# A change to a kernel

A Trainium2 kernel in Tile for eight cores. Each change is traced through the code before it is run; then its result is given, and at the end why.

## The inputs

From the reference program:

~~~python
kernel_name = 'mk_seq_preln_d1_jaxref_r4_e393f2'
~~~

The reference program's inputs, by name, type and shape, before any split over the cores:

~~~text
L0_attn_x: bfloat16 [32, 512, 256]
L0_attn_W_dq: bfloat16 [64, 256]
L0_attn_W_uq: bfloat16 [256, 64]
L0_attn_W_dkv: bfloat16 [64, 256]
L0_attn_W_uk: bfloat16 [256, 64]
L0_attn_W_uv: bfloat16 [256, 64]
L0_attn_W_o: bfloat16 [256, 256]
L0_ffn_weight: bfloat16 [256, 256]
L0_ffn_aux_weight1: bfloat16 [256, 256]
L0_ffn_aux_weight2: bfloat16 [256, 256]
L0_ffn_bias: bfloat16 [256]
~~~

## The kernel

This version passes the check below.

~~~python
from collections import defaultdict
from contextlib import ExitStack
from concourse import mybir
from concourse.kernels.custom_comms.operand import get_peer_info
from concourse.libnrt import PhysicalAddress, logical_to_physical_core_id
dt = mybir.dt
ALU = mybir.AluOpType
AF = mybir.ActivationFunctionType
AX = mybir.AxisListType
F16, F32, BF16 = dt.float16, dt.float32, dt.bfloat16
NB, T, C, NH, HD, KVL = 4, 512, 256, 16, 16, 64
NEG = -60000.0
EPS = 1e-5
def input_shard_spec():
    return {"L0_attn_x": (("core_a", "core_b", "hbm"), None, None)}
LAG = 10
NG = 6
NQ = 4 * NB
def kernel(tc, ins, outs):
    with ExitStack() as es:
        body(tc, ins, outs, es)
def to_rank0(arm):
    base = arm.logical - arm.logical % 8
    return get_peer_info(arm.pa, PhysicalAddress.from_phys(logical_to_physical_core_id(base, arm.node_id_4),
                                                           node_id=arm.node_id_4))
def body(tc, ins, outs, es):
    nc = tc.nc
    out = outs[0]
    x = ins["L0_attn_x"]
    ET = mybir.EngineType
    cst = es.enter_context(tc.sbuf_pool(name="cst", bufs=1))
    per = es.enter_context(tc.sbuf_pool(name="per", bufs=1))
    wk = es.enter_context(tc.sbuf_pool(name="wk", bufs=2))
    ptp = es.enter_context(tc.sbuf_pool(name="pt", bufs=5))
    psc = es.enter_context(tc.psum_pool(name="psc", bufs=2))
    pst = es.enter_context(tc.psum_pool(name="pst", bufs=4))
    es.enter_context(tc.manual_schedule(engines={ET.PE, ET.Activation, ET.DVE, ET.Pool, ET.SP}))
    def pm(shape, dtype, name):
        return pst.tile(shape, dtype, name=name, tag="b")
    xs = per.tile([128, NB, 4, C], BF16, name="xs")
    def load_x(b, js=range(4), eng=nc.sync):
        eng.dma_start(out=xs[:, b, js[0]:js[-1] + 1],
                      in_=x[b].rearrange("(j p) c -> p j c", p=128)[:, js[0]:js[-1] + 1])
    def load2(name, key, eng=nc.sync, copies=1):
        ap = ins[key].rearrange("(k p) m -> p k m", p=128)
        m = ap.shape[2]
        t = cst.tile([128, 2, copies * m], BF16, name=name)
        for i in range(copies):
            eng.dma_start(out=t[:, :, i * m:(i + 1) * m], in_=ap)
        return t
    load_x(0, range(0, 2))
    wuq = load2("wuq", "L0_attn_W_uq", nc.scalar)
    load_x(0, range(2, 4))
    wc = cst.tile([128, C], BF16, name="wc")
    nc.scalar.dma_start(out=wc[0:64], in_=ins["L0_attn_W_dq"][:, :])
    wuk = load2("wuk", "L0_attn_W_uk", nc.sync, 2)
    nc.scalar.dma_start(out=wc[64:128], in_=ins["L0_attn_W_dkv"][:, :])
    warm = cst.tile([128, 1], F32, name="warm")
    nc.vector.memset(warm[:], 0.0)
    nc.scalar.activation(out=warm[:], in_=warm[:], func=AF.Exp)
    onesb = cst.tile([128, 128], BF16, name="onesb")
    nc.vector.memset(onesb[:], 1.0)
    onesf = cst.tile([128, 512], F16, name="onesf")
    nc.vector.memset(onesf[:, 0:128], 1.0)
    nc.vector.memset(onesf[0:32, 128:512], 1.0)
    zer = cst.tile([32, 32], F16, name="zer")
    nc.vector.memset(zer[:], 0.0)
    mhalf = cst.tile([128, 4], F32, name="mhalf")
    nc.vector.memset(mhalf[:], -0.5)
    bsel = cst.tile([128, 128], BF16, name="bsel")
    nc.vector.memset(bsel[:], 0.0)
    nc.vector.memset(bsel[0:1, :], 1.0)
    biast = cst.tile([128, C], BF16, name="biast")
    nc.vector.memset(biast[:], 0.0)
    biasb = cst.tile([128, C], BF16, name="biasb")
    cmean = cst.tile([128, 128], F16, name="cmean")
    nc.vector.memset(cmean[:], 1.0 / C)
    def select(out, in_, pattern, base, cm, op, fill):
        nc.gpsimd.affine_select(out=out, in_=in_, pattern=pattern, base=base, channel_multiplier=cm,
                                compare_op=op, fill=fill)
    identb = cst.tile([128, 128], BF16, name="identb")
    select(identb[:], onesb[:], [[1, 128]], 0, -1, ALU.is_equal, 0.0)
    ident = cst.tile([128, 128], F16, name="ident")
    select(ident[:], onesf[:, 0:128], [[1, 128]], 0, -1, ALU.is_equal, 0.0)
    codes = cst.tile([128, 2, 544], F16, name="codes")
    sel = codes[:, 0, 0:512].rearrange("p (i t) -> p i t", i=4)
    tri = codes[:, 0, 512:544]
    selT = codes[:, 1, 0:512].rearrange("p (i t) -> p i t", i=4)
    triT = codes[:, 1, 512:544]
    BIG = 1024
    def fine_codes():
        one = onesf[0:32].rearrange("p (i t) -> p i t", i=4)
        select(sel[0:32], one, [[-32, 4], [1, 128]], 1, -1, ALU.is_equal, 0.0)
        select(sel[0:32], sel[0:32], [[-32, 4], [1, 128]], 1, BIG, ALU.is_ge, 1.0)
        select(tri[0:32], zer[:], [[-1, 32]], -1, 1, ALU.is_ge, NEG)
    def fine_codes_t():
        one = onesf[0:32].rearrange("p (i t) -> p i t", i=4)
        select(selT[0:32], one, [[-32, 4], [1, 128]], -1, -1, ALU.is_equal, 0.0)
        select(selT[0:32], selT[0:32], [[32, 4], [-1, 128]], 32 + 31 * BIG, -BIG, ALU.is_ge, 1.0)
        select(triT[0:32], zer[:], [[1, 32]], -1, -1, ALU.is_ge, NEG)
    def spread_codes(h):
        for r in range(1, 4):
            nc.sync.dma_start(out=codes[32 * r:32 * r + 32, h], in_=codes[0:32, h])
    fine_codes()
    spread_codes(0)
    onesk = cst.tile([128, 1], F32, name="onesk")
    nc.vector.tensor_reduce(out=onesk[:], in_=ident[:, 16:128:32], axis=AX.X, op=ALU.add)
    qPs = [per.tile([128, 4, T], F16, name=f"qP{u}") for u in range(2)]
    kPs = [per.tile([128, 4, T], F16, name=f"kP{u}") for u in range(2)]
    wcT = cst.tile([128, 2, 128], F16, name="wcT")
    WP = cst.tile([128, 4, 128], F16, name="WP")
    nc.vector.memset(WP[:].bitcast(F32), 0.0)
    G = cst.tile([64, 128], F16, name="G")
    veff = cst.tile([128, C], F16, name="veff")
    WF = cst.tile([128, 2, C], F16, name="WF")
    def heads_of(ps):
        return WP[ps].rearrange("p g (r d) -> p (g r) d", d=32)[:, :, 0:16]
    def transp2(src, dst):
        p = pm([128, 2, 2, 128], BF16, "tp")
        for a in range(2):
            for k in range(2):
                nc.tensor.transpose(p[:, a, k], src[:, k, a * 128:(a + 1) * 128], identb[:])
        nc.scalar.copy(out=dst[:], in_=p[:].rearrange("p a k m -> p a (k m)"))
    def contract(lhs, rhs, n=C):
        p = pm([lhs.shape[2], n], F32, "wp")
        for k in range(2):
            nc.tensor.matmul(p[:], lhsT=lhs[:, k], rhs=rhs[:, k], start=(k == 0), stop=(k == 1))
        return p
    def full(lhs, rhs):
        p = pm([128, 2, C], F32, "wp")
        for m in range(2):
            for k in range(2):
                nc.tensor.matmul(p[:, m], lhsT=lhs[:, k, m * 128:(m + 1) * 128], rhs=rhs[:, k],
                                 start=(k == 0), stop=(k == 1))
        return p
    def ln_stats(src, j, mv, nm):
        st = wk.tile([128, 6], F32, name="st" + nm)
        nc.vector.bn_stats(out=st[:], in_=src[:, j])
        nc.vector.bn_aggr(out=mv[:, j], in_=st[:])
    def ln_rstd(mv, nm, js=slice(0, 4), rs=None):
        if rs is None:
            rs = wk.tile([128, 4], F32, name="rs" + nm)
        nc.vector.tensor_scalar(out=rs[:, js], in0=mv[:, js, 1], scalar1=EPS, scalar2=None, op0=ALU.add)
        nc.gpsimd.tensor_tensor(out=rs[:, js], in0=rs[:, js], in1=mhalf[:, js], op=ALU.pow)
        return rs
    def ln_apply(eng, xn, src, j, mv, rs):
        eng.tensor_scalar(out=xn[:, j], in0=src[:, j], scalar1=mv[:, j, 0:1],
                          scalar2=rs[:, j:j + 1], op0=ALU.subtract, op1=ALU.mult)
    def ln_transpose(xn, xnT, copy, js=range(4)):
        n = len(js) * 128
        pT = pm([128, 2, n], F16, "xT")
        for i, j in enumerate(js):
            for k in range(2):
                nc.tensor.transpose(pT[:, k, i * 128:(i + 1) * 128], xn[:, j, k * 128:(k + 1) * 128], ident[:])
        copy(out=xnT[:, :, js[0] * 128:js[0] * 128 + n], in_=pT[:])
    state = {}
    def a_alloc(b):
        state[b] = dict(
            qP=qPs[b % 2], kP=kPs[b % 2],
            mv=wk.tile([128, 4, 2], F32, name="mv1"),
            xn=wk.tile([128, 4, C], F16, name="xn1"),
            xnT=wk.tile([128, 2, T], F16, name="xnT1"),
            cT=wk.tile([128, T], F16, name="cT"),
            V=wk.tile([128, 4, NH, 17], F16, name="V", bufs=3),
            x2=wk.tile([128, 4, C], F16, name="x2", bufs=3),
        )
        nc.gpsimd.memset(state[b]["V"][:, :, :, 16:17], 1.0)
        return state[b]
    def a_latent(b, copy, ts=slice(0, T)):
        s = state[b]
        n = ts.stop - ts.start
        p = pm([128, n], F32, "pj")
        for k in range(2):
            nc.tensor.matmul(p[:], lhsT=wcT[:, k], rhs=s["xnT"][:, k, ts], start=(k == 0), stop=(k == 1))
        copy(out=s["cT"][:, ts], in_=p[:])
    def a_heads(b, g, q_copy):
        s = state[b]
        ps = [pm([128, T], F32, "pj") for _ in range(2)]
        for i, p in enumerate(ps):
            rows = slice(64 * i, 64 * i + 64)
            nc.tensor.matmul(p[:], lhsT=WP[rows, g], rhs=s["cT"][rows], start=True, stop=True,
                             tile_position=(64 * i, 0))
        q_copy(out=s["qP"][:, g], in_=ps[0][:])
        nc.scalar.activation(out=s["kP"][:, g], in_=ps[1][:], func=AF.Identity, bias=onesk[:])
    def a_v(b, s2):
        s = state[b]
        p = pm([128, 2, C], F32, "pj")
        for i in range(2):
            st = 2 * s2 + i
            nc.tensor.matmul(p[:, i], lhsT=s["cT"][64:128, st * 128:(st + 1) * 128], rhs=veff[64:128],
                             start=True, stop=True, tile_position=(64, 0))
        nc.scalar.copy(out=s["V"][:, 2 * s2:2 * s2 + 2, :, 0:16], in_=p[:].rearrange("p s (h d) -> p s h d", h=NH))
    def score(p, b, r, g, j):
        qP, kP = state[b]["qP"], state[b]["kP"]
        rs = slice(32 * r, 32 * r + 32)
        kr = rs
        yield lambda: nc.tensor.matmul(p[:], lhsT=qP[kr, g, j * 128:(j + 1) * 128], rhs=kP[kr, g, 0:(j + 1) * 128],
                                       start=True, stop=False, tile_position=(32 * r, 0))
        for i in range(4):
            c0 = j * 128 + 32 * i
            yield lambda i=i, c0=c0: nc.tensor.matmul(p[:, c0:c0 + 32], lhsT=sel[rs, i], rhs=tri[rs],
                                                      start=False, stop=(i == 3), tile_position=(32 * r, 0))
    def reduce_max(out, in_):
        nc.vector.tensor_reduce(out=out, in_=in_, axis=AX.X, op=ALU.max, negate=True)
    def b_unit(n, k, nM):
        b, g = divmod(n, 4)
        p = psc.tile([128, 2, T], F32, name="sc")
        if k < 4:
            j, r0 = 3 - k // 2, 2 * (k % 2)
            w = 128 * (j + 1)
            ls = [list(score(p[:, h, 0:w], b, r0 + h, g, j)) for h in range(2)]
            return ls, lambda: reduce_max(nM[:, r0:r0 + 2, j], p[:, :, 0:w])
        r0 = 2 * (k % 2)
        ls = [list(score(p[:, h, 0:256], b, r0 + h, g, 1)) + list(score(p[:, h, 256:384], b, r0 + h, g, 0))
              for h in range(2)]
        def fin():
            reduce_max(nM[:, r0:r0 + 2, 1], p[:, :, 0:256])
            reduce_max(nM[:, r0:r0 + 2, 0], p[:, :, 256:384])
        return ls, fin
    def b_finish(n, nM):
        b, g = divmod(n, 4)
        pT = pm([16, 128], F16, "mT")
        nc.tensor.transpose(pT[:], nM[:].rearrange("p r j -> p (r j)"), ident[:])
        mT = wk.tile([16, 128], F16, name="mTs")
        nc.scalar.copy(out=mT[:], in_=pT[:])
        for r in range(4):
            nc.sync.dma_start(out=state[b]["qP"][32 * r + 16:32 * r + 17, g, :].rearrange("p (j t) -> p j t", j=4),
                              in_=mT[4 * r:4 * r + 4, :])
    UNITS = (((0, 0),), ((1, 0), (3, 384)), ((2, 0),))
    def score_t(p, b, unit, r, g):
        qP, kP = state[b]["qP"], state[b]["kP"]
        rs = slice(32 * r, 32 * r + 32)
        kr = rs
        for i, off in unit:
            w = T - i * 128
            yield lambda i=i, off=off, w=w: nc.tensor.matmul(
                p[:, off:off + w], lhsT=kP[kr, g, i * 128:(i + 1) * 128], rhs=qP[kr, g, i * 128:T],
                start=True, stop=False, tile_position=(32 * r, 0))
            for c in range(4):
                c0 = off + 32 * c
                yield lambda c=c, c0=c0: nc.tensor.matmul(
                    p[:, c0:c0 + 32], lhsT=selT[rs, c], rhs=triT[rs],
                    start=False, stop=(c == 3), tile_position=(32 * r, 0))
    def c_pair(n, ui, rr, heads, wide):
        b, g = divmod(n, 4)
        unit = UNITS[ui]
        tot = unit[-1][1] + T - unit[-1][0] * 128
        e = ptp.tile([128, 2, tot], F16, name=f"e{ui}")
        if wide:
            pp = psc.tile([128, 2, T], F32, name="sc")
            ps = [pp[:, 0], pp[:, 1]]
        else:
            ps = [pm([128, T], F32, "st")[:] for _ in range(2)]
        for h, r in enumerate(rr):
            for i, off in unit:
                heads[r][i] = (e[:, h], off)
        def fin():
            if wide:
                nc.scalar.activation(out=e[:], in_=pp[:, :, 0:tot], func=AF.Exp)
            else:
                for h in range(2):
                    nc.scalar.activation(out=e[:, h], in_=ps[h][:, 0:tot], func=AF.Exp)
        return [list(score_t(ps[h], b, unit, r, g)) for h, r in enumerate(rr)], fin
    def pv(n, heads, po, rr, js=range(4)):
        b, g = divmod(n, 4)
        V = state[b]["V"]
        for j in js:
            for r in rr:
                for i in range(j + 1):
                    e, off = heads[r][i]
                    c0 = off + (j - i) * 128
                    nc.tensor.matmul(po[:, j - js[0], r, :], lhsT=e[:, c0:c0 + 128], rhs=V[:, i, 4 * g + r, :],
                                     start=(i == 0), stop=(i == j))
    def pv_out(n, po, eng, js=range(4)):
        b, g = divmod(n, 4)
        gs = slice(64 * g, 64 * g + 64)
        jj = slice(js[0], js[-1] + 1)
        m = len(js)
        rec = wk.tile([128, m, 4, 1], F32, name=f"rec{m}")
        nc.vector.reciprocal(out=rec[:], in_=po[:, :, :, 16:17])
        y = wk.tile([128, m, 64], F32, name=f"y{m}")
        nc.vector.tensor_tensor(out=y[:].rearrange("p j (h d) -> p j h d", h=4),
                                in0=po[:, :, :, 0:16], in1=rec[:].broadcast_to([128, m, 4, 16]), op=ALU.mult)
        eng.tensor_tensor(out=state[b]["x2"][:, jj, gs], in0=y[:], in1=xs[:, b, jj, gs], op=ALU.add)
    def d_alloc(b):
        state[b].update(
            mv2=wk.tile([128, 4, 2], F32, name="mv2"),
            xn2=wk.tile([128, 4, C], F16, name="xn2"),
            xnT2=wk.tile([128, 2, T], F16, name="xnT2"),
            th=wk.tile([128, 4, C], F16, name="th"),
            ob=per.tile([128, 4, C], BF16, name=f"ob{b}"),
        )
    def d_ffn(b, s2, eng):
        s = state[b]
        p = pm([128, 2, C], F32, "pj")
        for i in range(2):
            j = 2 * s2 + i
            for k in range(2):
                nc.tensor.matmul(p[:, i], lhsT=s["xnT2"][:, k, j * 128:(j + 1) * 128], rhs=WF[:, k],
                                 start=(k == 0), stop=False)
            nc.tensor.matmul(p[:, i], lhsT=bsel[:], rhs=biast[:], start=False, stop=True)
        sl = slice(2 * s2, 2 * s2 + 2)
        nc.scalar.activation(out=s["th"][:, sl], in_=p[:], func=AF.Tanh)
        eng.tensor_tensor(out=s["ob"][:, sl], in0=s["th"][:, sl], in1=s["x2"][:, sl], op=ALU.add)
    PIECES = [(b, (0, 1, 2, 3)) for b in range(NB - 1)] + [(NB - 1, (0, 1)), (NB - 1, (2, 3))]
    land = [per.tile([128, 7, len(js) * C], BF16, name=f"land{i}") for i, (b, js) in enumerate(PIECES)]
    cc = es.enter_context(tc.collective(replica_groups=[list(range(8))], shared_outs=[t[:] for t in land],
                                        sems=len(PIECES)))
    def mine(i):
        b, js = PIECES[i]
        return state[b]["ob"][:, js[0]:js[-1] + 1]
    def send(i):
        for arm in tc.SwitchCoreId([ET.Pool], n=128):
            rank = arm.logical % 8
            if rank:
                to = to_rank0(arm)
                cc.remote_dma(land[i][:, rank - 1], mine(i).rearrange("p j c -> p (j c)"), remote_sem=cc.sems[i],
                              pid=to.peer_pid, routing_id=to.peer_routing_id, dma_engine_mask=to.peer_dma_mask)
            else:
                cc.wait_entry_barrier(synchronizes=[land[i][:]])
                total = 0
                for r in range(1, 8):
                    peer = PhysicalAddress.from_phys(logical_to_physical_core_id(arm.logical + r, arm.node_id_4),
                                                     node_id=arm.node_id_4)
                    total += bin(get_peer_info(peer, arm.pa).peer_dma_mask).count("1")
                cc.wait_inc(cc.sems[i], total, acquire=[land[i][:]])
    def store(i):
        b, js = PIECES[i]
        for arm in tc.SwitchCoreId([ET.SP], n=128):
            if arm.logical % 8 == 0:
                for r in range(8):
                    nc.sync.dma_start(
                        out=out[NB * r + b].rearrange("(j p) c -> p j c", p=128)[:, js[0]:js[-1] + 1],
                        in_=land[i][:, r - 1].rearrange("p (j c) -> p j c", j=len(js)) if r else mine(i))
    s0 = a_alloc(0)
    p = pm([128, 2, 128], BF16, "tp")
    for k in range(2):
        nc.tensor.transpose(p[:, k], wc[:, k * 128:(k + 1) * 128], identb[:])
    nc.scalar.copy(out=wcT[:], in_=p[:])
    p = pm([64, 2, 128], BF16, "tp")
    for k in range(2):
        nc.tensor.transpose(p[:, k], wuq[:, k], identb[:])
    nc.scalar.mul(out=heads_of(slice(0, 64)), in_=p[:].rearrange("p k (h d) -> p (k h) d", d=16), mul=0.25)
    p = contract(wuq, wuk, 128)
    nc.scalar.copy(out=G[:], in_=p[:])
    p = pm([128, C], F32, "wp")
    nc.tensor.matmul(p[:], lhsT=G[:], rhs=wc[0:64], start=True, stop=True)
    nc.scalar.copy(out=heads_of(slice(64, 128)), in_=p[64:128].rearrange("p (h d) -> p h d", d=16))
    rs = None
    for js in (range(0, 2), range(2, 4)):
        for j in js:
            ln_stats(xs[:, 0], j, s0["mv"], "1")
        rs = ln_rstd(s0["mv"], "1", slice(js[0], js[-1] + 1), rs)
        if js[0]:
            for jj in range(2):
                ln_apply(nc.vector, s0["xn"], xs[:, 0], jj, s0["mv"], rs)
    for j in (2, 3):
        ln_apply(nc.vector, s0["xn"], xs[:, 0], j, s0["mv"], rs)
    fine_codes_t()
    spread_codes(1)
    for h in range(2):
        ln_transpose(s0["xn"], s0["xnT"], nc.vector.tensor_copy, range(2 * h, 2 * h + 2))
        a_latent(0, nc.scalar.copy, slice(256 * h, 256 * h + 256))
    a_heads(0, 0, nc.vector.tensor_copy)
    wuv = load2("wuv", "L0_attn_W_uv", nc.sync, 2)
    wo = load2("wo", "L0_attn_W_o")
    load_x(1)
    w1 = load2("w1", "L0_ffn_weight")
    w2 = load2("w2", "L0_ffn_aux_weight1")
    w3 = load2("w3", "L0_ffn_aux_weight2")
    bias = ins["L0_ffn_bias"].rearrange("(o c) -> o c", o=1)
    nc.sync.dma_start(out=biast[0:1, :], in_=bias)
    nc.sync.dma_start(out=biasb[:], in_=bias.broadcast_to([128, C]))
    load_x(2)
    load_x(3)
    fill = defaultdict(list)
    def at(g, fn):
        fill[g].append(fn)
    woT = cst.tile([128, 2, C], BF16, name="woT")
    w1T = cst.tile([128, 2, C], BF16, name="w1T")
    W12T = cst.tile([128, 2, C], F16, name="W12T")
    def fold(dst, mk, rows=slice(0, 128)):
        p = mk()
        nc.scalar.copy(out=dst[rows], in_=p[rows])
    def center_wf():
        p = pm([128, C], F32, "wp")
        for k in range(2):
            nc.tensor.matmul(p[:], lhsT=cmean[:], rhs=WF0[:, k], start=(k == 0), stop=(k == 1))
        for k in range(2):
            nc.vector.tensor_tensor(out=WF[:, k], in0=WF0[:, k], in1=p[:], op=ALU.subtract)
    WF0 = cst.tile([128, 2, C], F16, name="WF0")
    at(1, lambda: a_heads(0, 1, nc.scalar.copy))
    at(7, lambda: a_heads(0, 2, nc.scalar.copy))
    at(13, lambda: a_heads(0, 3, nc.scalar.copy))
    at(3, lambda: transp2(wo, woT))
    at(5, lambda: fold(veff, lambda: contract(wuv, woT), slice(64, 128)))
    at(8, lambda: a_v(0, 0))
    at(9, lambda: a_v(0, 1))
    at(18, lambda: transp2(w1, w1T))
    at(20, lambda: fold(W12T, lambda: full(w2, w1T)))
    at(21, lambda: fold(WF0, lambda: full(W12T, w3)))
    at(27, center_wf)
    for b in range(1, NB):
        g0 = 24 * (b - 1)
        at(g0 + 2, lambda b=b: a_alloc(b))
        for j in range(4):
            at(g0 + 2 + j, lambda b=b, j=j: ln_stats(xs[:, b], j, state[b]["mv"], "1"))
        at(g0 + 5, lambda b=b: state[b].update(rs=ln_rstd(state[b]["mv"], "1")))
        for j in range(4):
            at(g0 + 5, lambda b=b, j=j: ln_apply(nc.gpsimd, state[b]["xn"], xs[:, b], j, state[b]["mv"],
                                                 state[b]["rs"]))
        at(g0 + 15, lambda b=b: ln_transpose(state[b]["xn"], state[b]["xnT"], nc.scalar.copy))
        at(g0 + 16, lambda b=b: a_latent(b, nc.scalar.copy))
        for g in range(4):
            at(g0 + 20 + 6 * g, lambda b=b, g=g: a_heads(b, g, nc.scalar.copy))
        for s2 in range(2):
            at(g0 + 33 + s2, lambda b=b, s2=s2: a_v(b, s2))
    for b in range(NB - 1):
        g0 = 24 * (b + 1) + LAG + 2
        at(g0, lambda b=b: d_alloc(b))
        for j in range(4):
            at(g0 + 1 + j, lambda b=b, j=j: ln_stats(state[b]["x2"], j, state[b]["mv2"], "2"))
        at(g0 + 4, lambda b=b: state[b].update(rs2=ln_rstd(state[b]["mv2"], "2")))
        for j in range(4):
            at(g0 + 4, lambda b=b, j=j: ln_apply(nc.gpsimd, state[b]["xn2"], state[b]["x2"], j, state[b]["mv2"],
                                                 state[b]["rs2"]))
        at(g0 + 9, lambda b=b: ln_transpose(state[b]["xn2"], state[b]["xnT2"], nc.scalar.copy))
        for s2 in range(2):
            at(g0 + 15 + s2, lambda b=b, s2=s2: d_ffn(b, s2, nc.gpsimd))
        at(g0 + 17, lambda b=b: send(b))
        at(min(g0 + 26, NG * NQ + LAG - 2), lambda b=b: store(b))
    nMs, heads = {}, {}
    pos = {}
    def pv_piece(n, half):
        if half == 0:
            pos[n] = pm([128, 4, 4, 17], F32, "po")
        pv(n, heads[n], pos[n], (2 * half, 2 * half + 1))
        if half == 1:
            pv_out(n, pos[n], nc.gpsimd)
    for n in range(NQ):
        at(NG * n + NG, lambda n=n: b_finish(n, nMs[n]))
        for half in range(2) if n < NQ - 1 else ():
            at(NG * n + LAG + NG + half, lambda n=n, half=half: pv_piece(n, half))
    for gi in range(NG * NQ + LAG):
        lists, fins = [], []
        if gi < NG * NQ:
            n, k = divmod(gi, NG)
            if k == 0:
                nMs[n] = wk.tile([128, 4, 4], F16, name="nM")
            ls, fin = b_unit(n, k, nMs[n])
            lists += ls
            fins.append(fin)
        ci = gi - LAG
        if 0 <= ci < NG * NQ:
            n, k = divmod(ci, NG)
            if k == 0:
                heads[n] = [{} for _ in range(4)]
            ls, fin = c_pair(n, k // 2, (2, 3) if k % 2 == 0 else (0, 1), heads[n], gi >= NG * NQ)
            lists += ls
            fins.append(fin)
        while any(lists):
            for l in lists:
                if l:
                    l.pop(0)()
        for fin in fins:
            fin()
        for fn in fill[gi]:
            fn()
    b = NB - 1
    s = state[b]
    d_alloc(b)
    hs = wk.tile([128, 4, C], F16, name="hs")
    pos = []
    for h in range(2):
        js = range(2 * h, 2 * h + 2)
        po = pm([128, 2, 4, 17], F32, "po")
        pv(NQ - 1, heads[NQ - 1], po, (2, 3, 0, 1), js)
        pos.append(po)
    rs2 = None
    for h in range(2):
        js = range(2 * h, 2 * h + 2)
        pv_out(NQ - 1, pos[h], nc.vector, js)
        ln_transpose(s["x2"], s["xnT2"], nc.scalar.copy, js)
        for j in js:
            ln_stats(s["x2"], j, s["mv2"], "2")
        rs2 = ln_rstd(s["mv2"], "2", slice(2 * h, 2 * h + 2), rs2)
    for h in range(2):
        js = range(2 * h, 2 * h + 2)
        p = pm([128, 2, C], F32, "pj")
        for i, j in enumerate(js):
            for k in range(2):
                nc.tensor.matmul(p[:, i], lhsT=s["xnT2"][:, k, j * 128:(j + 1) * 128], rhs=WF[:, k],
                                 start=(k == 0), stop=(k == 1))
        for i, j in enumerate(js):
            nc.vector.scalar_tensor_tensor(out=hs[:, j], in0=p[:, i], scalar=rs2[:, j:j + 1], in1=biasb[:],
                                           op0=ALU.mult, op1=ALU.add)
        sl = slice(2 * h, 2 * h + 2)
        nc.scalar.activation(out=s["th"][:, sl], in_=hs[:, sl], func=AF.Tanh)
        nc.vector.tensor_tensor(out=s["ob"][:, sl], in0=s["th"][:, sl], in1=s["x2"][:, sl], op=ALU.add)
        send(NB - 1 + h)
    for h in range(2):
        store(NB - 1 + h)
~~~

## The check

Each version is built for the chip and then run in the instruction-level simulator with its race detector on. The run must end, and the outputs must be finite and agree with the reference within bounds. A version can fail by a data race, a semaphore race, a deadlock, NaN or inf, wrong values, a read of memory that it has not written, or a refusal by the build. The simulator fills memory that was never written with NaN and refuses most reads of bytes that still belong to an earlier tile. Tile gives a tile its slot at its first write; tiles of one tag take their slots in the order in which the code first writes them, while other ready work may be reordered; a deadlock over slots is found when the kernel is built.

## Change 1, to the kernel above

~~~diff
--- before.py
+++ after.py
@@ -108,13 +108,15 @@
     qPs = [per.tile([128, 4, T], F16, name=f"qP{u}") for u in range(2)]
     kPs = [per.tile([128, 4, T], F16, name=f"kP{u}") for u in range(2)]
     wcT = cst.tile([128, 2, 128], F16, name="wcT")
-    WP = cst.tile([128, 4, 128], F16, name="WP")
+    WU = cst.tile([128, C], F16, name="WU")
+    WP = cst.tile([128, 128], F16, name="WP")
     nc.vector.memset(WP[:].bitcast(F32), 0.0)
     G = cst.tile([64, 128], F16, name="G")
     veff = cst.tile([128, C], F16, name="veff")
     WF = cst.tile([128, 2, C], F16, name="WF")
-    def heads_of(ps):
-        return WP[ps].rearrange("p g (r d) -> p (g r) d", d=32)[:, :, 0:16]
+    def pad_heads(ps):
+        nc.vector.tensor_copy(out=WP[ps].rearrange("p (r d) -> p r d", d=32)[:, :, 0:16],
+                              in_=WU[ps, 0:64].rearrange("p (r d) -> p r d", d=16))
     def transp2(src, dst):
         p = pm([128, 2, 2, 128], BF16, "tp")
         for a in range(2):
@@ -160,6 +162,7 @@
             mv=wk.tile([128, 4, 2], F32, name="mv1"),
             xn=wk.tile([128, 4, C], F16, name="xn1"),
             xnT=wk.tile([128, 2, T], F16, name="xnT1"),
+            u=wk.tile([128, 2, 2, T], F16, name="u"),
             cT=wk.tile([128, T], F16, name="cT"),
             V=wk.tile([128, 4, NH, 17], F16, name="V", bufs=3),
             x2=wk.tile([128, 4, C], F16, name="x2", bufs=3),
@@ -173,15 +176,30 @@
         for k in range(2):
             nc.tensor.matmul(p[:], lhsT=wcT[:, k], rhs=s["xnT"][:, k, ts], start=(k == 0), stop=(k == 1))
         copy(out=s["cT"][:, ts], in_=p[:])
-    def a_heads(b, g, q_copy):
+    def a_first(b):
         s = state[b]
         ps = [pm([128, T], F32, "pj") for _ in range(2)]
         for i, p in enumerate(ps):
             rows = slice(64 * i, 64 * i + 64)
-            nc.tensor.matmul(p[:], lhsT=WP[rows, g], rhs=s["cT"][rows], start=True, stop=True,
+            nc.tensor.matmul(p[:], lhsT=WP[rows], rhs=s["cT"][rows], start=True, stop=True,
                              tile_position=(64 * i, 0))
-        q_copy(out=s["qP"][:, g], in_=ps[0][:])
-        nc.scalar.activation(out=s["kP"][:, g], in_=ps[1][:], func=AF.Identity, bias=onesk[:])
+        nc.vector.tensor_copy(out=s["qP"][:, 0], in_=ps[0][:])
+        nc.scalar.activation(out=s["kP"][:, 0], in_=ps[1][:], func=AF.Identity, bias=onesk[:])
+    def a_heads(b, a):
+        s = state[b]
+        ps = [pm([128, T], F32, "pj") for _ in range(2)]
+        for i, p in enumerate(ps):
+            rows = slice(64 * i, 64 * i + 64)
+            nc.tensor.matmul(p[:], lhsT=WU[rows, a * 128:(a + 1) * 128], rhs=s["cT"][rows], start=True, stop=True,
+                             tile_position=(64 * i, 0))
+        for i, p in enumerate(ps):
+            nc.scalar.copy(out=s["u"][:, i, a], in_=p[:])
+    def a_place(b, i, q, slots=slice(0, 2), eng=nc.sync):
+        s = state[b]
+        dst = s["kP"] if i else s["qP"]
+        for r in (2, 3, 0, 1):
+            eng.dma_start(out=dst[32 * r:32 * r + 16, q:4:2][:, slots],
+                          in_=s["u"][64 * q + 16 * r:64 * q + 16 * r + 16, i, slots])
     def a_v(b, s2):
         s = state[b]
         p = pm([128, 2, C], F32, "pj")
@@ -193,7 +211,7 @@
     def score(p, b, r, g, j):
         qP, kP = state[b]["qP"], state[b]["kP"]
         rs = slice(32 * r, 32 * r + 32)
-        kr = rs
+        kr = slice(32 * r, 32 * r + 16)
         yield lambda: nc.tensor.matmul(p[:], lhsT=qP[kr, g, j * 128:(j + 1) * 128], rhs=kP[kr, g, 0:(j + 1) * 128],
                                        start=True, stop=False, tile_position=(32 * r, 0))
         for i in range(4):
@@ -223,43 +241,51 @@
         nc.tensor.transpose(pT[:], nM[:].rearrange("p r j -> p (r j)"), ident[:])
         mT = wk.tile([16, 128], F16, name="mTs")
         nc.scalar.copy(out=mT[:], in_=pT[:])
-        for r in range(4):
+        for r in (2, 3, 0, 1):
             nc.sync.dma_start(out=state[b]["qP"][32 * r + 16:32 * r + 17, g, :].rearrange("p (j t) -> p j t", j=4),
                               in_=mT[4 * r:4 * r + 4, :])
-    UNITS = (((0, 0),), ((1, 0), (3, 384)), ((2, 0),))
+    UNITS = (((0, 0, 512),), ((1, 128, 512), (3, 384, 512)), ((2, 256, 512),))
+    HALVES = (((0, 0, 256), (1, 128, 256)), ((0, 256, 512), (1, 256, 512)), ((2, 256, 512), (3, 384, 512)))
+    def units_of(n):
+        return HALVES if n == NQ - 1 else UNITS
     def score_t(p, b, unit, r, g):
         qP, kP = state[b]["qP"], state[b]["kP"]
         rs = slice(32 * r, 32 * r + 32)
-        kr = rs
-        for i, off in unit:
-            w = T - i * 128
-            yield lambda i=i, off=off, w=w: nc.tensor.matmul(
-                p[:, off:off + w], lhsT=kP[kr, g, i * 128:(i + 1) * 128], rhs=qP[kr, g, i * 128:T],
-                start=True, stop=False, tile_position=(32 * r, 0))
-            for c in range(4):
+        kr = slice(32 * r, 32 * r + 17)
+        off = 0
+        for i, t0, t1 in unit:
+            diag = t0 == 128 * i
+            yield lambda i=i, off=off, t0=t0, t1=t1, diag=diag: nc.tensor.matmul(
+                p[:, off:off + t1 - t0], lhsT=kP[kr, g, i * 128:(i + 1) * 128], rhs=qP[kr, g, t0:t1],
+                start=True, stop=not diag, tile_position=(32 * r, 0))
+            for c in range(4) if diag else ():
                 c0 = off + 32 * c
                 yield lambda c=c, c0=c0: nc.tensor.matmul(
                     p[:, c0:c0 + 32], lhsT=selT[rs, c], rhs=triT[rs],
                     start=False, stop=(c == 3), tile_position=(32 * r, 0))
+            off += t1 - t0
     def c_pair(n, ui, rr, heads, wide):
         b, g = divmod(n, 4)
-        unit = UNITS[ui]
-        tot = unit[-1][1] + T - unit[-1][0] * 128
-        e = ptp.tile([128, 2, tot], F16, name=f"e{ui}")
+        unit = units_of(n)[ui]
+        tot = sum(t1 - t0 for _, t0, t1 in unit)
+        e = ptp.tile([128, 2, 512], F16, name=f"e{ui}")
         if wide:
             pp = psc.tile([128, 2, T], F32, name="sc")
             ps = [pp[:, 0], pp[:, 1]]
         else:
             ps = [pm([128, T], F32, "st")[:] for _ in range(2)]
         for h, r in enumerate(rr):
-            for i, off in unit:
-                heads[r][i] = (e[:, h], off)
+            off = 0
+            for i, t0, t1 in unit:
+                for t in range(t0, t1, 128):
+                    heads[r][i, t // 128] = e[:, h, off:off + 128]
+                    off += 128
         def fin():
             if wide:
-                nc.scalar.activation(out=e[:], in_=pp[:, :, 0:tot], func=AF.Exp)
+                nc.scalar.activation(out=e[:, :, 0:tot], in_=pp[:, :, 0:tot], func=AF.Exp)
             else:
                 for h in range(2):
-                    nc.scalar.activation(out=e[:, h], in_=ps[h][:, 0:tot], func=AF.Exp)
+                    nc.scalar.activation(out=e[:, h, 0:tot], in_=ps[h][:, 0:tot], func=AF.Exp)
         return [list(score_t(ps[h], b, unit, r, g)) for h, r in enumerate(rr)], fin
     def pv(n, heads, po, rr, js=range(4)):
         b, g = divmod(n, 4)
@@ -267,9 +293,7 @@
         for j in js:
             for r in rr:
                 for i in range(j + 1):
-                    e, off = heads[r][i]
-                    c0 = off + (j - i) * 128
-                    nc.tensor.matmul(po[:, j - js[0], r, :], lhsT=e[:, c0:c0 + 128], rhs=V[:, i, 4 * g + r, :],
+                    nc.tensor.matmul(po[:, j - js[0], r, :], lhsT=heads[r][i, j], rhs=V[:, i, 4 * g + r, :],
                                      start=(i == 0), stop=(i == j))
     def pv_out(n, po, eng, js=range(4)):
         b, g = divmod(n, 4)
@@ -340,28 +364,29 @@
     p = pm([64, 2, 128], BF16, "tp")
     for k in range(2):
         nc.tensor.transpose(p[:, k], wuq[:, k], identb[:])
-    nc.scalar.mul(out=heads_of(slice(0, 64)), in_=p[:].rearrange("p k (h d) -> p (k h) d", d=16), mul=0.25)
+    nc.scalar.mul(out=WU[0:64], in_=p[:].rearrange("p k m -> p (k m)"), mul=0.25)
     p = contract(wuq, wuk, 128)
     nc.scalar.copy(out=G[:], in_=p[:])
-    p = pm([128, C], F32, "wp")
-    nc.tensor.matmul(p[:], lhsT=G[:], rhs=wc[0:64], start=True, stop=True)
-    nc.scalar.copy(out=heads_of(slice(64, 128)), in_=p[64:128].rearrange("p (h d) -> p h d", d=16))
     rs = None
     for js in (range(0, 2), range(2, 4)):
         for j in js:
             ln_stats(xs[:, 0], j, s0["mv"], "1")
         rs = ln_rstd(s0["mv"], "1", slice(js[0], js[-1] + 1), rs)
-        if js[0]:
-            for jj in range(2):
-                ln_apply(nc.vector, s0["xn"], xs[:, 0], jj, s0["mv"], rs)
-    for j in (2, 3):
+    for j in range(4):
         ln_apply(nc.vector, s0["xn"], xs[:, 0], j, s0["mv"], rs)
+    nc.gpsimd.memset(kPs[1][:], 1.0)
     fine_codes_t()
     spread_codes(1)
+    ln_transpose(s0["xn"], s0["xnT"], nc.scalar.copy, range(0, 2))
+    p = pm([128, C], F32, "wp")
+    nc.tensor.matmul(p[:], lhsT=G[:], rhs=wc[0:64], start=True, stop=True)
+    nc.scalar.copy(out=WU[64:128], in_=p[64:128])
+    ln_transpose(s0["xn"], s0["xnT"], nc.vector.tensor_copy, range(2, 4))
     for h in range(2):
-        ln_transpose(s0["xn"], s0["xnT"], nc.vector.tensor_copy, range(2 * h, 2 * h + 2))
         a_latent(0, nc.scalar.copy, slice(256 * h, 256 * h + 256))
-    a_heads(0, 0, nc.vector.tensor_copy)
+    pad_heads(slice(0, 64))
+    pad_heads(slice(64, 128))
+    a_first(0)
     wuv = load2("wuv", "L0_attn_W_uv", nc.sync, 2)
     wo = load2("wo", "L0_attn_W_o")
     load_x(1)
@@ -374,8 +399,11 @@
     load_x(2)
     load_x(3)
     fill = defaultdict(list)
-    def at(g, fn):
+    pe_fill = set()
+    def at(g, fn, pe=False):
         fill[g].append(fn)
+        if pe:
+            pe_fill.add(fn)
     woT = cst.tile([128, 2, C], BF16, name="woT")
     w1T = cst.tile([128, 2, C], BF16, name="w1T")
     W12T = cst.tile([128, 2, C], F16, name="W12T")
@@ -389,9 +417,13 @@
         for k in range(2):
             nc.vector.tensor_tensor(out=WF[:, k], in0=WF0[:, k], in1=p[:], op=ALU.subtract)
     WF0 = cst.tile([128, 2, C], F16, name="WF0")
-    at(1, lambda: a_heads(0, 1, nc.scalar.copy))
-    at(7, lambda: a_heads(0, 2, nc.scalar.copy))
-    at(13, lambda: a_heads(0, 3, nc.scalar.copy))
+    at(0, lambda: nc.gpsimd.memset(kPs[0][:, 1:4], 1.0))
+    at(0, lambda: a_heads(0, 0))
+    at(0, lambda: a_heads(0, 1))
+    at(0, lambda: a_place(0, 0, 1))
+    at(0, lambda: a_place(0, 1, 1, eng=nc.scalar))
+    at(1, lambda: a_place(0, 0, 0, slice(1, 2)))
+    at(1, lambda: a_place(0, 1, 0, slice(1, 2)))
     at(3, lambda: transp2(wo, woT))
     at(5, lambda: fold(veff, lambda: contract(wuv, woT), slice(64, 128)))
     at(8, lambda: a_v(0, 0))
@@ -409,12 +441,14 @@
         for j in range(4):
             at(g0 + 5, lambda b=b, j=j: ln_apply(nc.gpsimd, state[b]["xn"], xs[:, b], j, state[b]["mv"],
                                                  state[b]["rs"]))
-        at(g0 + 15, lambda b=b: ln_transpose(state[b]["xn"], state[b]["xnT"], nc.scalar.copy))
-        at(g0 + 16, lambda b=b: a_latent(b, nc.scalar.copy))
-        for g in range(4):
-            at(g0 + 20 + 6 * g, lambda b=b, g=g: a_heads(b, g, nc.scalar.copy))
+        at(g0 + 9, lambda b=b: ln_transpose(state[b]["xn"], state[b]["xnT"], nc.scalar.copy), True)
+        at(g0 + 10, lambda b=b: a_latent(b, nc.scalar.copy), True)
+        for a in range(2):
+            at(g0 + 12 + a, lambda b=b, a=a: a_heads(b, a), True)
+        for k, (q, i) in enumerate(((0, 0), (0, 1), (1, 0), (1, 1))):
+            at(g0 + (13, 15, 19, 21)[k], lambda b=b, q=q, i=i: a_place(b, i, q))
         for s2 in range(2):
-            at(g0 + 33 + s2, lambda b=b, s2=s2: a_v(b, s2))
+            at(g0 + 33 + s2, lambda b=b, s2=s2: a_v(b, s2), True)
     for b in range(NB - 1):
         g0 = 24 * (b + 1) + LAG + 2
         at(g0, lambda b=b: d_alloc(b))
@@ -424,11 +458,11 @@
         for j in range(4):
             at(g0 + 4, lambda b=b, j=j: ln_apply(nc.gpsimd, state[b]["xn2"], state[b]["x2"], j, state[b]["mv2"],
                                                  state[b]["rs2"]))
-        at(g0 + 9, lambda b=b: ln_transpose(state[b]["xn2"], state[b]["xnT2"], nc.scalar.copy))
+        at(g0 + 9, lambda b=b: ln_transpose(state[b]["xn2"], state[b]["xnT2"], nc.scalar.copy), True)
         for s2 in range(2):
-            at(g0 + 15 + s2, lambda b=b, s2=s2: d_ffn(b, s2, nc.gpsimd))
-        at(g0 + 17, lambda b=b: send(b))
-        at(min(g0 + 26, NG * NQ + LAG - 2), lambda b=b: store(b))
+            at(g0 + 11 + s2, lambda b=b, s2=s2: d_ffn(b, s2, nc.gpsimd), True)
+        at(g0 + 12, lambda b=b: send(b))
+        at(min(g0 + 20, NG * NQ + LAG - 2), lambda b=b: store(b))
     nMs, heads = {}, {}
     pos = {}
     def pv_piece(n, half):
@@ -440,7 +474,48 @@
     for n in range(NQ):
         at(NG * n + NG, lambda n=n: b_finish(n, nMs[n]))
         for half in range(2) if n < NQ - 1 else ():
-            at(NG * n + LAG + NG + half, lambda n=n, half=half: pv_piece(n, half))
+            at(NG * n + LAG + NG + half, lambda n=n, half=half: pv_piece(n, half), True)
+    bl = NB - 1
+    last = {}
+    def l_attend(h):
+        js = range(2 * h, 2 * h + 2)
+        po = pm([128, 2, 4, 17], F32, "po")
+        pv(NQ - 1, heads[NQ - 1], po, (2, 3, 0, 1), js)
+        pv_out(NQ - 1, po, nc.vector, js)
+        s = state[bl]
+        ln_transpose(s["x2"], s["xnT2"], nc.scalar.copy if h else nc.vector.tensor_copy, js)
+        quad_stats(3, js)
+        for j in js:
+            nc.vector.bn_aggr(out=s["mv2"][:, j], in_=last["st"][:, j].rearrange("p q s -> p (q s)"))
+        last["rs"] = ln_rstd(s["mv2"], "2", slice(2 * h, 2 * h + 2), last.get("rs"))
+    def l_ffn(h):
+        s = state[bl]
+        js = range(2 * h, 2 * h + 2)
+        p = pm([128, 2, C], F32, "pj")
+        for i, j in enumerate(js):
+            for k in range(2):
+                nc.tensor.matmul(p[:, i], lhsT=s["xnT2"][:, k, j * 128:(j + 1) * 128], rhs=WF[:, k],
+                                 start=(k == 0), stop=(k == 1))
+        for i, j in enumerate(js):
+            nc.vector.scalar_tensor_tensor(out=last["hs"][:, j], in0=p[:, i], scalar=last["rs"][:, j:j + 1],
+                                           in1=biasb[:], op0=ALU.mult, op1=ALU.add)
+        sl = slice(2 * h, 2 * h + 2)
+        nc.scalar.activation(out=s["th"][:, sl], in_=last["hs"][:, sl], func=AF.Tanh)
+        nc.vector.tensor_tensor(out=s["ob"][:, sl], in0=s["th"][:, sl], in1=s["x2"][:, sl], op=ALU.add)
+        send(NB - 1 + h)
+    def quad_stats(g, js):
+        for j in js:
+            nc.vector.bn_stats(out=last["st"][:, j, g], in_=state[bl]["x2"][:, j, 64 * g:64 * g + 64])
+    def l_alloc():
+        d_alloc(bl)
+        last["hs"] = wk.tile([128, 4, C], F16, name="hs")
+        last["st"] = wk.tile([128, 4, 4, 6], F32, name="st3")
+    end = NG * NQ + LAG
+    at(end - 16, l_alloc)
+    for g in range(3):
+        at(NG * (4 * bl + g) + LAG + NG + 3, lambda g=g: quad_stats(g, range(4)))
+    at(end - 4, lambda: l_attend(0))
+    at(end - 2, lambda: l_ffn(0))
     for gi in range(NG * NQ + LAG):
         lists, fins = [], []
         if gi < NG * NQ:
@@ -458,45 +533,17 @@
             ls, fin = c_pair(n, k // 2, (2, 3) if k % 2 == 0 else (0, 1), heads[n], gi >= NG * NQ)
             lists += ls
             fins.append(fin)
-        while any(lists):
-            for l in lists:
-                if l:
-                    l.pop(0)()
+        split = len(lists) == 4 and any(fn in pe_fill for fn in fill[gi - 1])
+        for part in ((lists[:2], lists[2:]) if split else (lists,)):
+            while any(part):
+                for l in part:
+                    if l:
+                        l.pop(0)()
         for fin in fins:
             fin()
         for fn in fill[gi]:
             fn()
-    b = NB - 1
-    s = state[b]
-    d_alloc(b)
-    hs = wk.tile([128, 4, C], F16, name="hs")
-    pos = []
-    for h in range(2):
-        js = range(2 * h, 2 * h + 2)
-        po = pm([128, 2, 4, 17], F32, "po")
-        pv(NQ - 1, heads[NQ - 1], po, (2, 3, 0, 1), js)
-        pos.append(po)
-    rs2 = None
-    for h in range(2):
-        js = range(2 * h, 2 * h + 2)
-        pv_out(NQ - 1, pos[h], nc.vector, js)
-        ln_transpose(s["x2"], s["xnT2"], nc.scalar.copy, js)
-        for j in js:
-            ln_stats(s["x2"], j, s["mv2"], "2")
-        rs2 = ln_rstd(s["mv2"], "2", slice(2 * h, 2 * h + 2), rs2)
-    for h in range(2):
-        js = range(2 * h, 2 * h + 2)
-        p = pm([128, 2, C], F32, "pj")
-        for i, j in enumerate(js):
-            for k in range(2):
-                nc.tensor.matmul(p[:, i], lhsT=s["xnT2"][:, k, j * 128:(j + 1) * 128], rhs=WF[:, k],
-                                 start=(k == 0), stop=(k == 1))
-        for i, j in enumerate(js):
-            nc.vector.scalar_tensor_tensor(out=hs[:, j], in0=p[:, i], scalar=rs2[:, j:j + 1], in1=biasb[:],
-                                           op0=ALU.mult, op1=ALU.add)
-        sl = slice(2 * h, 2 * h + 2)
-        nc.scalar.activation(out=s["th"][:, sl], in_=hs[:, sl], func=AF.Tanh)
-        nc.vector.tensor_tensor(out=s["ob"][:, sl], in0=s["th"][:, sl], in1=s["x2"][:, sl], op=ALU.add)
-        send(NB - 1 + h)
+    l_attend(1)
+    l_ffn(1)
     for h in range(2):
         store(NB - 1 + h)
~~~

### Trace

1. The hunks in order.
   - `WP` shrinks to [128,128]; `WU` [128,256] is new; `pad_heads` copies `WU` into `WP` on DVE.
   - `a_alloc` gains `u` [128,2,2,512] F16.
   - `a_first`, a new `a_heads` and `a_place` fill `qP`/`kP`, groups 1 to 3 of batch 0 and all later groups by DMA.
   - `score` contracts 16 rows, `score_t` 17.
   - `UNITS` carries (i, t0, t1); `HALVES` serves n=15; `e` tiles become 512 wide; `heads[r][i, j]` holds slices.
   - The prologue is reordered; `kPs[1]` and `kPs[0][:, 1:4]` get memsets of 1.0.
   - `at` gains a `pe` flag; the batch work, `d_ffn`, `send` and `store` move earlier.
   - The tail becomes `l_alloc`, `quad_stats`, `l_attend`, `l_ffn`, partly inside the loop, with a new tile `st3`.
   - The matmul lists may be issued in two parts.

2. Do the new weights land in the right columns? `WU[0:64]` takes `p k m -> p (k m)`, 256 columns, so head h sits at 16h. `pad_heads` takes columns 0:64, heads 0 to 3, into 32-wide slots of `WP`, whose other columns hold zero from the memset. `a_first` with `bias=onesk[:]` then puts 1 in row 32r+16 of `kP[:, 0]`. `WU[64:128]` is written before `pad_heads(slice(64, 128))`. This closes.

3. Does `a_place` match heads? In `a_heads`, half a puts head 8a+4q+r at partition 64q+16r of `u[:, i, a]`. `dst[32r:32r+16, q:4:2]` selects groups q and q+2, thus g = 2a+q. For batch 0, groups 1 and 3 come from q=1, and group 2 from `slice(1, 2)` with q=0; group 0 comes from `a_first`. All four are filled.

4. Who writes row 16, and are rows 17 to 31 read? `score` reads 32r to 32r+15 only. `score_t` reads one more row: in `kP` it is 1.0 by memset or bias, and `a_place` never touches it, so batch 2 inherits it. In `qP` it is the `b_finish` DMA. Group 0 of `kPs[0]` keeps its bias row. Rows 17 to 31 of groups 1 to 3 of `qP` stay unwritten but no operand covers them.

5. Can placement overwrite operands in use? Batch b places at g0+13 to g0+21 with g0 = 24(b-1). Batch b-2, which shares the buffers, issues its last `c_pair` at g0+9. Batch b first scores at g0+24. The code order is sound and Tile tracks the tiles.

6. Do the units of n=15 cover every (i, j)? `HALVES[0]`: (0,0),(0,1),(1,1), 384 columns. `HALVES[1]`: (0,2),(0,3),(1,2),(1,3), 512. `HALVES[2]`: (2,2),(2,3),(3,3), 384. Off-diagonal parts set `stop=not diag`, True, with no mask; diagonal parts get four masks straight after their start. The Trainium skill's PSUM page says that `first_mm` clears bits of the bank and leaves data, so a second start in the same bank spares the finished first part. The 384 written columns of `e` are the ones read.

7. Does a `po` tile held across two steps block tag "b"? `po` is taken at gi = 6n+16 and last read at 6n+17. In the latter step come two "st" tiles, then for some batches `d_ffn(b, 0)` (24(b+1)+23, remainder 5), one tile. That makes four with `po`, and there are four buffers. The a-side fills fall on remainders 3, 4, 0 and 1, not 5. No cycle appears.

8. Space: `u` adds 8 KiB, `e2` about 5 KiB, the rest is small. The large items are `land` 56 KiB, `qP`/`kP` 16, `e` 30, `wk` about 50, `xs` and `ob` 16, constants under 20: well below about 208 KiB.

9. Is `send(b)` behind the writes of `ob`? Both `d_ffn(b, 1)` and `send(b)` are in fill[g0+12], and `d_ffn` is appended first. For b=2, g0=84: ffn at 95 and 96, send at 96, store at min(104, 104). That order holds.

10. Now the tail, with numbers. `end = NG * NQ + LAG` = 96+10 = 106. `l_alloc` is at 90. `at(end - 4, lambda: l_attend(0))` is at gi 102. n=15 has ci 90 to 95, so gi 100 to 105; unit 0 of both head pairs is done at 101. The exponentials that `l_attend(0)` needs for j=0,1 exist.

11. Do the statistics exist there? `l_attend(0)` calls `quad_stats(3, js)` and then `bn_aggr` with `in_=last["st"][:, j].rearrange("p q s -> p (q s)")`, which reads all four q for j=0 and 1. The q=3 entries come from that call. The q=0..2 entries come from `at(NG * (4 * bl + g) + LAG + NG + 3, ...)`: g=0 gives 6·12+19 = 91; g=1 gives 97; g=2 gives 6·14+19 = 103.

12. 103 is after 102. Could another line write `st[:, 0:2, 2]` earlier? `last["st"]` is written only in `quad_stats`, and its callers are these three fills and the one with g=3. `fill[102]` runs wholly before `fill[103]`, and `manual_schedule` names DVE among its engines. The data itself was available, as `pv_piece(14, 1)` runs at 6·14+17 = 101, yet the statistics call comes two steps later. There is no memset of `st3`.

13. What do those bytes hold? `st3` is allocated once, under its own tag, so no earlier tile of that tag left data in its slot. Twelve of the 24 values per row would be from q=0,1, six from q=3, and six, at q=2, never written. `bn_aggr` for j=0 reads them first. The simulator's NaN fill would otherwise pass through `mv2`, `ln_rstd`, and `hs` to `ob`. For j=2,3, `l_attend(1)` runs after the loop, with all four quads written.

14. Weighing: the placement, unit and slot changes close. The read of q=2 at step 102 before its write at step 103 is in program order, so it happens on every schedule and every core. The forecast is a failure by reading unwritten memory, with NaN as the consequence should the read itself go unflagged.

Verdict before the run: it reads memory that it has not written, or goes out of bounds (chance of passing: 4 in 100).

### Result

The version read memory that it had not written, or went out of bounds.

~~~text
concourse.bass_interp.WorkerFailure: Worker process crashed during simulation: 1 (exit code 1), 2 (exit code 1), 3 (exit code 1), 4 (exit code 1), 5 (exit code 1), 6 (exit code 1), 7 (exit code 1), 8 (exit code 1)
Worker 1 raised RuntimeError: Attempt to read data for sbuf tensor st3_4908 (id: 268) accessed memory that's partially uninitialized
(The other workers' errors are in this exception's `raised`, and on stderr.)
~~~

## Trying a fix

Steps 11 to 13 found it. The tensor `st3_4908` is `last["st"]`. With `in_=last["st"][:, j]`, `bn_aggr` reads the q=2 entries at 102, while their `quad_stats` fill stands at 103. Moving the three fills one step earlier supplies every quad and drops none.

~~~diff
--- before.py
+++ after.py
@@ -514,5 +514,5 @@
     at(end - 16, l_alloc)
     for g in range(3):
-        at(NG * (4 * bl + g) + LAG + NG + 3, lambda g=g: quad_stats(g, range(4)))
+        at(NG * (4 * bl + g) + LAG + NG + 2, lambda g=g: quad_stats(g, range(4)))
     at(end - 4, lambda: l_attend(0))
     at(end - 2, lambda: l_ffn(0))
~~~

The fills now fall at 90, 96 and 102. At 90 `l_alloc` is appended first; at 102 `quad_stats(2, ...)` is appended before `l_attend(0)`. Their `x2` columns come from `pv_piece` at 89, 95 and 101. No tile or byte is added. The remaining risk is a fault after 102 that the read hid, in `l_ffn(0)`, the early send or the last two halves. Their tiles and exponentials check out, so a pass is likely. Chance of passing: 88 in 100.

The patched version passed the check.

The pass confirms that fills at 90, 96 and 102 give `bn_aggr` every quad, and that nothing after 102 was hidden behind the refused read; the patched version was not run on a chip. It cures the fault. It gives up one step of distance: the q=2 statistics now share step 102 with `l_attend(0)` and rest on append order. Moving `l_attend(0)` to 103, after the old fill there, would be another place to mend.

## Why change 1 failed

The rule that decides the case is that a DVE instruction such as `bn_aggr` may not read bytes never written; it comes from the check. Before the change `ln_stats` ran after the loop, behind `pv_out` for the same rows, and took all 256 columns of `x2` at once, so no partial statistics could be missing.

By the same order a chip would read quad 2 too early (inferred, not run): leftover bytes would enter the variance that scales j = 0 and 1 of the last batch before the tanh.

The trace in hindsight. The forecast was right. Steps 11 and 12 decided it, and step 13's count of 12 + 6 written and 6 unwritten values recounts. Step 7's list of remainders leaves out `a_v(0, 0)` at 8, remainder 2; its conclusion stands, since the first `po` is taken at 16. Steps 13 and 14 left open whether the read would be flagged or would show up as NaN; the message settles that it is refused. The first run stopped there and so could not confirm all the closures of steps 2 to 10. The patched version keeps the lines those steps traced and passes, which bears their conclusions out in the simulator. The trace named no second fault, and none showed.

To carry over. When work from an epilogue is moved into numbered steps of a loop, compute every producer's and consumer's step number. Check that each slice a full-tile read covers has been written by then, including the append order within a shared step.
